# A change to a kernel

A Trainium2 kernel in raw Bass. Each change is traced through the code before it is run; then its result is given, and at the end why.

## The inputs

From the reference program:

~~~python
kernel_name = 'mk_prb_d2_jaxref_r4_c7d531'
~~~

The reference program's inputs, by name, type and shape:

~~~text
L0_attn_hidden_states: float32 [4, 1024, 256]
L0_attn_alpha: float32 [1, 1, 256]
L0_attn_fc_w: float32 [256, 256]
L0_attn_fc_b: float32 [256]
L0_attn_fc_r_w: float32 [256, 256]
L0_attn_fc_r_b: float32 [256]
L0_attn_fc_i_w: float32 [256, 256]
L0_attn_fc_i_b: float32 [256]
L0_attn_fc_gate_w: float32 [256, 256]
L0_attn_fc_gate_b: float32 [256]
L0_attn_norm_w: float32 [256]
L0_attn_norm2_w: float32 [256]
L0_attn_mlp_gate_w: float32 [768, 256]
L0_attn_mlp_gate_b: float32 [768]
L0_attn_mlp_fc_w: float32 [768, 256]
L0_attn_mlp_fc_b: float32 [768]
L0_attn_out_w: float32 [256, 768]
L0_attn_out_b: float32 [256]
L0_ffn_fast_b: float32 [16, 16]
L0_ffn_w_fc: float32 [1024, 256]
L0_ffn_w_proj: float32 [256, 1024]
L0_ffn_u: float32 [1024, 16]
L0_ffn_v: float32 [16, 256]
L0_ffn_gate: float32 []
L1_attn_norm_w: float32 [256]
L1_attn_skip_w: float32 [512, 256]
L1_attn_in_w: float32 [512, 256]
L1_attn_conv_w: float32 [512, 4]
L1_attn_conv_b: float32 [512]
L1_attn_wd1: float32 [64, 512]
L1_attn_wd2: float32 [512, 64]
L1_attn_wd2_b: float32 [512]
L1_attn_wB: float32 [16, 512]
L1_attn_wC: float32 [16, 512]
L1_attn_A_log: float32 [512, 16]
L1_attn_W_D: float32 [512]
L1_attn_out_w: float32 [256, 512]
L1_ffn_gate_w: float32 [256, 8]
L1_ffn_gate_b: float32 [8]
L1_ffn_w1: float32 [8, 256, 2048]
L1_ffn_b1: float32 [8, 2048]
L1_ffn_w2: float32 [8, 1024, 256]
L1_ffn_b2: float32 [8, 256]
~~~

## The kernel

This version passes the check below. Parts that the changes do not touch are left out, as marked.

~~~python
from contextlib import ExitStack
import concourse.bass as bass
from concourse import mybir
P = 128
F32 = mybir.dt.float32
BF16 = mybir.dt.bfloat16
I32 = mybir.dt.int32
U32 = mybir.dt.uint32
ALU = mybir.AluOpType
ACT = mybir.ActivationFunctionType
AX_X = mybir.AxisListType.X
NTOK = 4096
SEQ = 1024
D = 256
KD = D // P
T = 512
NCH = NTOK // T
CPS = SEQ // T
SUB = T // P
# ... lines 20 to 22 left out
KH = HID // P
# ... lines 24 to 27 left out
BANKS = 8
# ... lines 29 to 40 left out
def layer0(nc, dram):
    order = ([f"F{m}" for m in range(KH)] + ["MS"]
# ... lines 43 to 47 left out
    place = {g: (p % BANKS, p // BANKS) for p, g in enumerate(order)}
    with ExitStack() as ctx:
        def sb(name, shape, dt=F32):
            return ctx.enter_context(nc.sbuf_tensor(name, shape, dt))
        def sem(name):
            return ctx.enter_context(nc.semaphore(name))
# ... lines 54 to 59 left out
        vec = sb("vec", [P, NV0])
# ... lines 61 to 74 left out
        sp = sb("sp", [P, 3, KD])
# ... lines 76 to 84 left out
        x1p = sb("x1p", [P, SUB, D])
# ... lines 86 to 114 left out
        filled = [sem(f"filled{i}") for i in range(BANKS)]
        drained = [sem(f"drained{i}") for i in range(BANKS)]
# ... lines 117 to 133 left out
        s_carry = sem("s_carry")
# ... lines 135 to 144 left out
        def wait_filled(eng, g, c):
            b, i = place[g]
            eng.wait_ge(filled[b], c * uses + (uses + i + 1))
        def wait_drained(eng, g, c):
            b, i = place[g]
            eng.wait_ge(drained[b], c * uses + (uses + i + 1))
        def wait_bank(pe, g, c):
            b, i = place[g]
            pe.wait_ge(drained[b], c * uses + (uses + i))
# ... lines 154 to 168 left out
        def _(sp_):
# ... lines 170 to 186 left out
            for s in (x1p_out, xn1_out, xrT_out):
                sp_.wait_ge(s, 16 * NCH + 16)
        @block.gpsimd
        def _(pool):
# ... lines 191 to 196 left out
            def row_scales(sm, mvt, done, base, eps_rms):
                var = mvt[:, :, 1]
                pool.tensor_tensor(sm[:, 0], var, eps_ln[:], ALU.add).then_inc(done, 1)
# ... lines 200 to 202 left out
                pool.tensor_tensor(sm[:, 2], sm[:, 1], sm[:, 1], ALU.mult).then_inc(done, 1)
                pool.wait_ge(done, base + 3)
                pool.tensor_tensor(sm[:, 3], sm[:, 2], var, ALU.mult).then_inc(done, 1)
                pool.wait_ge(done, base + 4)
                pool.tensor_tensor(sm[:, 2], sm[:, 3], eps_rms[:], ALU.add).then_inc(done, 1)
# ... lines 208 to 210 left out
                pool.tensor_tensor(sm[:, 5], sm[:, 4], sm[:, 1], ALU.mult).then_inc(done, 1)
            pool.wait_ge(s_st, 9)
            row_scales(small, mv, s_pw, 0, eps_rms0)
            with pool.Fori(0, NCH) as c:
                pool.wait_ge(s_st, c * 9 + 18)
                row_scales(small, mv, s_pw, c * 7 + 7, eps_rms0)
                for m in range(KH):
                    wait_drained(pool, f"F{m}", c)
                    pool.tensor_tensor(fT[:, m], fT[:, m], fT[:, m], ALU.mult).then_inc(s_fsq, 1)
# ... lines 220 to 222 left out
        def _(act):
# ... lines 224 to 229 left out
            act.activation(sp[:, 2], sp[:, 1], ACT.Ln, bias=1.0).then_inc(s_prepa, 1)
            act.activation(mT[:, 0:2 * KD], w_f[:].rearrange("p k (a n) -> p (k a) n", n=T), ACT.Abs).then_inc(s_prepa, 1)
            act.activation(fT[:, 0:KH // 2], w_j[:].rearrange("p (k a) n -> p k (a n)", a=2), ACT.Abs).then_inc(s_prepa, 1)
            def project(c):
                for k in range(KD):
                    wait_filled(act, f"XT{k}", c)
                    inc_drained(act.activation(xnT[:, k], ps(f"XT{k}")[:], ACT.Copy), f"XT{k}")
                for name, dst, b, f in (("R", rT, "r_b", ACT.Sigmoid), ("I", iT, "i_b", ACT.Sigmoid),
                                        ("GA", gT, "gate_b", ACT.Gelu)):
                    for k in range(KD):
                        wait_filled(act, f"{name}{k}", c)
                        inc_drained(act.activation(dst[:, k], ps(f"{name}{k}")[:], f,
                                                   bias=vec[:, V0[b] + k:V0[b] + k + 1]), f"{name}{k}")
            act.wait_ge(s_prep, 1)
            project(-1)
            with act.Fori(0, NCH) as c:
# ... lines 246 to 253 left out
                for k in range(KD):
                    act.wait_ge(s_a2, c * KD + (k + 1))
                    act.activation(qT[:, k], qT[:, k], ACT.Sqrt, bias=1.0, scale=-1.0).then_inc(s_q, 1)
# ... lines 257 to 264 left out
                inc_drained(act.activation(rms[:], ps("MS")[:], ACT.Sqrt, bias=eps0[:, 0:1]), "MS")
                for m in range(KM):
# ... lines 267 to 270 left out
                    inc_drained(act.activation(mg[:, m % 2], ps(g)[:], ACT.Gelu,
                                               bias=vec[:, V0["mg_b"] + m:V0["mg_b"] + m + 1]), g)
                project(c)
                act.wait_ge(xrT_out, c * 16 + 16)
                for k in range(KD):
                    wait_filled(act, f"Q{k}", c)
                    inc_drained(act.activation(xr1T[:, k], ps(f"Q{k}")[:], ACT.Copy), f"Q{k}")
        @block.vector
        def _(dve):
# ... lines 280 to 282 left out
            def step(ins, then_wait=True):
                ins.then_inc(s_prep, 1)
# ... lines 285 to 318 left out
            def normalise(src, mvt, st, sm, c, s_stat, s_pow, s_out, dst_n, dst_r):
                for s in range(SUB):
                    dve.bn_stats(st[:, s], src[:, s]).then_inc(s_stat, 1)
# ... lines 322 to 326 left out
            def centre(src, mvt, sm, s_out, dst_n, dst_r):
                for s in range(SUB):
                    dve.tensor_scalar(dst_n[:, s], src[:, s], mvt[:, s, 0:1], sm[:, 1, s:s + 1],
                                      ALU.subtract, ALU.mult).then_inc(s_out, 1)
                    dve.tensor_scalar(dst_r[:, s], src[:, s], mvt[:, s, 0:1], sm[:, 5, s:s + 1],
                                      ALU.subtract, ALU.mult).then_inc(s_out, 1)
# ... lines 333 to 349 left out
            dve.sem_inc(s_scan, KD)
            dve.sem_inc(s_rinv, 1)
            dve.sem_inc(s_carry, 3)
            dve.sem_inc(xrT_out, 16)
            dve.sem_inc(x1p_out, 16)
            dve.sem_inc(xn1_out, 16)
            project(-1)
            dve.wait_ge(s_const, 9)
            with dve.Fori(0, NCH) as c:
                for k in range(KD):
                    dve.wait_ge(s_a, c * KD + (k + 1))
                    dve.tensor_tensor(qT[:, k], aT[:, k], aT[:, k], ALU.mult).then_inc(s_a2, 1)
                for k in range(KD):
                    dve.wait_ge(s_q, c * KD + (k + 1))
                    wait_drained(dve, f"H{k}", c - 1)
                    dve.tensor_tensor(tT[:, k], tT[:, k], qT[:, k], ALU.mult).then_inc(s_s, 1)
                for k in range(KD):
                    dve.wait_ge(s_s, c * KD + (k + 1))
                    dve.wait_ge(s_carry, c * 3 + 3)
                    dve.tensor_tensor_scan(oT[:, k], aT[:, k], tT[:, k], carry[:, k:k + 1],
                                           ALU.mult, ALU.add).then_inc(s_scan, 1)
                for k in range(KD):
                    dve.wait_ge(s_scan, c * KD + (KD + k + 1))
                    dve.tensor_scalar(carry[:, k:k + 1], oT[:, k, T - 1:T], keep[:, 0:1], None, ALU.mult).then_inc(s_carry, 1)
                dve.wait_ge(s_carry, c * 3 + 5)
                dve.tensor_scalar(keep[:], keep[:], -1.0, 1.0, ALU.mult, ALU.add).then_inc(s_carry, 1)
                for k in range(KD):
                    wait_drained(dve, f"GA{k}", c - 1)
                    dve.tensor_tensor(oT[:, k], oT[:, k], gT[:, k], ALU.mult).then_inc(s_og, 1)
                for k in range(KD):
                    dve.wait_ge(s_og, c * KD + (k + 1))
                    wait_drained(dve, f"XT{k}", c - 1)
                    dve.tensor_tensor(hs2[:, k], oT[:, k], xnT[:, k], ALU.add).then_inc(s_hs2, 1)
# ... lines 383 to 389 left out
                for k in range(KD):
                    dve.tensor_tensor(h2[:, k], hs2[:, k], rinv[:], ALU.mult).then_inc(s_h2, 1)
# ... lines 392 to 401 left out
                for j in range(2):
                    wait_filled(dve, f"O{j}", c)
                    inc_drained(dve.tensor_tensor(x1[:, 2 * j:2 * j + 2], ps(f"O{j}")[:].rearrange("p (s d) -> p s d", s=2),
                                                  xres[:, 2 * j:2 * j + 2], ALU.add), f"O{j}")
                wait_drained(dve, "O0", c)
                wait_drained(dve, "O1", c)
# ... lines 408 to 415 left out
                for s in range(SUB):
                    dve.tensor_tensor(x1p[:, s], x1[:, s], xn1[:, s], ALU.add).then_inc(s_l1, 1)
# ... lines 418 to 425 left out
        def _(pe):
            mm = pe.matmul
# ... lines 428 to 430 left out
            mm(bank[0][0:RANK, 0:D], low_b[:], low_v[:], start=True, stop=True).then_inc(p_prep, 1)
# ... lines 432 to 448 left out
            first = order.index("XT0")
            after = order.index("N0")
            for b in range(BANKS):
                skipped = sum(1 for p in range(first) if p % BANKS == b)
                pe.sem_inc(drained[b], skipped)
                pe.sem_inc(filled[b], skipped)
# ... lines 455 to 477 left out
            for p in range(after, len(order)):
                b = p % BANKS
                pe.wait_ge(drained[b], p // BANKS)
                pe.sem_inc(filled[b], 1)
                pe.sem_inc(drained[b], 1)
            with pe.Fori(0, NCH) as c:
# ... lines 484 to 496 left out
                for j in range(2):
                    wait_bank(pe, f"O{j}", c)
                    for s in (2 * j, 2 * j + 1):
# ... lines 500 to 502 left out
                        for k in range(KD):
                            mm(out[:, k * P:(k + 1) * P], hs2[:, k, cols], ident[:], start=False, stop=False,
                               skip_group_check=True)
# ... lines 506 to 509 left out
                        for m in range(KM):
                            if s == 0:
                                wait_drained(pe, f"MF{m}", c)
                            last = mm(out, mT[:, m, cols], w_o[:, m], start=False, stop=(s % 2 == 1 and m == KM - 1),
                                      skip_group_check=True)
# ... lines 515 to 522 left out
                for s in range(SUB):
                    for k in range(KD):
                        if s == 0:
                            wait_drained(pe, f"N{k}", c)
                        last = mm(ps("L")[:, s * 8:(s + 1) * 8], xn1T[:, k, s * P:(s + 1) * P], gw[:, k],
# ... lines 528 to 532 left out
KE = E_IN // P
NST = 16
DR = 64
TAPS = 4
PAD = TAPS - 1
NSEQ = NTOK // SEQ
V1 = {}
_at = 0
for _name, _n in (("norm_w", KD), ("conv_w", KE * TAPS), ("conv_b", KE), ("dt_b", KE), ("A_log", KE * NST),
                  ("W_D", KE)):
    V1[_name] = _at
    _at += _n
NV1 = _at
def mamba(nc, dram):
# ... lines 547 to 570 stand in the diff
        def sem(name):
            return ctx.enter_context(nc.semaphore("m_" + name))
        ybank = [ctx.enter_context(nc.psum_tensor(f"m_y{e}", [P, T], F32)) for e in range(KE)]
        ring = [ctx.enter_context(nc.psum_tensor(f"m_ring{i}", [P, T], F32)) for i in range(RING)]
        w_si = sb("w_si", [P, KD, 2 * E_IN])
        w_x = sb("w_x", [P, KE, DR + 2 * NST])
        w_dt = sb("w_dt", [DR, E_IN])
        w_out = sb("w_out", [P, KE, D])
        vec = sb("vec", [P, NV1])
        A = sb("A", [P, KE * NST])
        ident = sb("ident", [P, P])
        sel = sb("sel", [3 * 2 * NST, 2 * NST, P], BF16)
        xr = sb("xr", [P, KD, T])
        xpad = [sb(f"xpad{h}", [P, KE, PAD + T]) for h in range(2)]
        cv = sb("cv", [P, KE, T])
        xs = [sb(f"xs{h}", [P, KE, T]) for h in range(2)]
        sk = [sb(f"sk{h}", [P, KE, T]) for h in range(2)]
        dl = [sb(f"dl{h}", [P, KE, T]) for h in range(2)]
        ux = [sb(f"ux{h}", [P, KE, T]) for h in range(2)]
        bc3 = [sb(f"bc3{h}", [3 * 2 * NST, T], BF16) for h in range(2)]
        bcr = sb("bcr", [2 * NST, T])
        bc2 = sb("bc2", [2 * NST, T], BF16)
        dr = sb("dr", [DR, T])
# ... lines 594 to 596 left out
        bb = sb("bb", [P, 2, T])
        bx = sb("bx", [P, 2, KE, T])
        hh = sb("hh", [P, 1, KE, T])
        hc = sb("hc", [P, 2, KE, T])
        carry = sb("carry", [P, NST, KE])
        y1 = ez
        mo = sb("mo", [P, SUB, D])
        filled = [sem(f"filled{i}") for i in range(RING)]
# ... lines 605 to 615 stand in the diff
            p = place[kind][g]
            if kind == "first":
                return p % RING, p // RING
            return (lead + p) % RING, i * (per // RING) + (lead + p) // RING
        def bank_of(g, at):
            return (place[at[0]][g] + (0 if at[0] == "first" else lead)) % RING
        def wait_filled(eng, g, at):
            b, k = spot(g, at)
            eng.wait_ge(filled[b], k + 1)
        def wait_drained(eng, g, at):
            b, k = spot(g, at)
            eng.wait_ge(drained[b], k + 1)
        def wait_bank(pe, g, at):
            b, k = spot(g, at)
            if not (isinstance(k, int) and k == 0):
                pe.wait_ge(drained[b], k)
        def inc(ins, sems, g, at):
            ins.then_inc(sems[bank_of(g, at)], 1)
# ... lines 634 to 661 stand in the diff
        def _(sp):
            sp.dma_start(xr[:], dram["xrT"][0:P]).then_inc(xr_in, 16)
            for dst, src in w_loads:
                sp.dma_start(dst[:], src).then_inc(w_in, 16)
            def ahead_of(at, q, h, slots):
                if 6 in slots:
# ... lines 668 to 679 stand in the diff
            pool.memset(sel[:], 0.0).then_inc(s_sel, 1)
            pool.memset(xpad[0][:, :, 0:PAD], 0.0).then_inc(s_pad, 1)
            for j in range(3):
                pool.wait_ge(s_sel, j + 1)
# ... lines 684 to 689 stand in the diff
                    pool.wait_ge(s_ux, i * 1 + 1)
                pool.wait_ge(s_scan, i * (NST * KE) + (8 + KE * (n - 1)))
                pool.tensor_tensor(bx[:, n % 2], ux[h][:], bb[:, n % 2:n % 2 + 1, :].to_broadcast([P, KE, T]),
                                   ALU.mult).then_inc(s_bx, 1)
            program(pool, lambda *_: None, step, lambda *_: None)
        @block.scalar
        def _(act):
            act.wait_ge(w_in, 16 * len(w_loads))
            act.activation(A[:], vec[:, V1["A_log"]:V1["A_log"] + KE * NST], ACT.Exp).then_inc(s_prep, 1)
            act.sem_inc(mo_out, 16)
            def b_row(i, n, at):
                wait_filled(act, f"B{n}", at)
                act.wait_ge(s_bx, i * NST + (n + 1))
                inc(act.activation(bb[:, n % 2], tile_of(f"B{n}", at)[:], ACT.Copy), drained, f"B{n}", at)
            def decays(i, h, n):
                if n == 0:
                    act.wait_ge(s_dl, i * 3 + 3)
                    act.wait_ge(s_A, 1)
                act.wait_ge(s_scan, i * (NST * KE) + (8 + KE * (n - 1)))
                for e in range(KE):
                    act.activation(dA[:, n % 2, e], dl[h][:, e], ACT.Exp,
# ... lines 711 to 741 stand in the diff
                        act.activation(ez[:], ez[:], ACT.Exp, scale=-1.0).then_inc(s_ez, 1)
                    if n == 12:
                        act.wait_ge(s_dl, q * 3 + 1)
                        act.activation(cv[:], cv[:], ACT.Ln).then_inc(s_ln, 1)
            def step(at, i, h, n, last):
                for g, of_next in spread_at(n):
                    if g[0] == "B" and not (last and of_next):
                        b_row(i + 1 if of_next else i, int(g[1:]), at)
                if n < NST - 1:
# ... lines 751 to 762 stand in the diff
                if at[0] == "first":
                    b_row(0, 0, START)
                    b_row(0, 1, START)
                    decays(0, 0, 0)
            program(act, ahead_first, step, end)
        @block.vector
        def _(dve):
            dve.wait_ge(s_prep, 1)
            dve.tensor_scalar(A[:], A[:], -1.0, None, ALU.mult).then_inc(s_A, 1)
            for k in range(KD):
# ... lines 773 to 784 stand in the diff
                            dve.tensor_copy(xpad[1][:, e, 0:PAD], xpad[0][:, e, T:T + PAD]).then_inc(s_pad, 1)
                            dve.wait_ge(s_pad, (q - 1) * 2 + (e + 2))
                        wait_drained(dve, f"IN{e}", at)
                        dve.tensor_scalar(cv[:, e], xpad[h][:, e, 0:T], w[0], vec[:, V1["conv_b"] + e:V1["conv_b"] + e + 1],
                                          ALU.mult, ALU.add).then_inc(s_conv, 1)
                        for k in range(1, TAPS):
# ... lines 791 to 797 stand in the diff
                        dve.sem_inc(s_bcd, 1)
                        wait_drained(dve, "BC", at)
# ... lines 800 to 806 stand in the diff
                        dve.scalar_tensor_tensor(out=ez[:], in0=cv[:], scalar=-1.0, in1=ez[:], op0=ALU.add,
                                                 op1=ALU.subtract).then_inc(s_dl, 1)
                    if n == 13:
                        dve.wait_ge(s_ln, q + 1)
                        dve.tensor_tensor(ez[:], cv[:], ez[:], ALU.subtract).then_inc(s_dl, 1)
                        dve.wait_ge(s_dl, q * 3 + 2)
                        dve.scalar_tensor_tensor(out=dl[h][:], in0=z[:], scalar=0.0, in1=ez[:], op0=ALU.max,
# ... lines 814 to 825 stand in the diff
                    dve.wait_ge(s_carry, i * (NST // 2) + n)
# ... lines 827 to 836 stand in the diff
                inc(dve.tensor_tensor(hc[:, n % 2], hh[:, 0],
                                      tile_of(f"C{n}", here)[:].rearrange("p (o t) -> p o t", o=1).to_broadcast([P, KE, T]),
# ... lines 839 to 853 stand in the diff
            mm = pe.matmul
            pe.wait_ge(w_in, 16 * len(w_loads))
            pe.wait_ge(s_prep, 1 + KD)
            pe.wait_ge(s_id, 2)
            pe.wait_ge(s_sel, 4)
            pe.sem_inc(s_y, 2)
            def spread(g, q, h, at):
                n = int(g[1:]) + (NST if g[0] == "C" else 0)
                wait_bank(pe, g, at)
                if g == "B0":
# ... lines 864 to 870 stand in the diff
                        out = tile_of(g, at)
                        if g[:2] in ("IN", "SK"):
                            e = int(g[2:])
                            if g == "IN0":
                                pe.wait_ge(xr_in, q * 16 + 16)
                            col = (E_IN if g[:2] == "IN" else 0) + e * P
# ... lines 877 to 883 stand in the diff
                                          start=(e == 0), stop=(e == KE - 1))
                        else:
                            e = int(g[2:])
# ... lines 887 to 894 stand in the diff
                        wait_bank(pe, g, at)
                        pe.sem_inc(filled[bank_of(g, at)], 1)
                        pe.sem_inc(drained[bank_of(g, at)], 1)
            def step(at, i, h, n, last):
                for g, of_next in spread_at(n):
                    if not of_next:
# ... lines 901 to 906 stand in the diff
                    pe.wait_ge(s_yf, i * KE + KE)
# ... lines 908 to 923 stand in the diff
FF = 1024
KF = FF // P
NJ = NTOK // P
NPICK = TOPK * NJ
S = 256
NT_NEED = (NTOK * TOPK + NE * (S - 1)) // S
NT = NT_NEED + NT_NEED % 2
NSLOT = NT * S
TMAX = NTOK // S
def routing(nc, dram):
    with ExitStack() as ctx:
        def sb(name, shape, dt=F32):
            return ctx.enter_context(nc.sbuf_tensor("r_" + name, shape, dt))
        def sem(name):
            return ctx.enter_context(nc.semaphore("r_" + name))
        ps_before = ctx.enter_context(nc.psum_tensor("r_ps_before", [P, NPICK * NE], F32))
        ps_total = ctx.enter_context(nc.psum_tensor("r_ps_total", [P, NPICK * NE], F32))
        rows = sb("rows", [P, NJ, D])
        zero = sb("zero", [P, 8 * D])
        lg = sb("lg", [P, NJ, NE])
        m8 = sb("m8", [P, NJ, 8])
        i8 = sb("i8", [P, NJ, 8], U32)
        pick = sb("pick", [P, TOPK, NJ])
        oh = sb("oh", [P, NPICK, NE])
        wts = sb("wts", [P, TOPK, NJ])
        ex = sb("ex", [P, 3, NJ])
# ... lines 950 to 961 left out
        before = sb("before", [P, NPICK, NE])
# ... lines 963 to 968 left out
        s_c, s_z, s_d, s_ex, s_mm, s_sc, s_out = (sem("c"), sem("z"), sem("d"), sem("ex"), sem("mm"), sem("sc"),
# ... lines 970 to 972 left out
        def _(pool):
# ... lines 974 to 984 left out
            pool.wait_ge(zero_out, 16 * (NSLOT // (8 * P)))
            pool.wait_ge(rows_in, 16)
            pool.wait_ge(s_d, D_STEPS)
            for a in range(NPICK):
                pool.indirect_dma_start(dram["xg"][:, :], bass.IndirectOffsetOnAxis(ap=dst[:, a:a + 1], axis=0),
                                        rows[:, a % NJ, :], None).then_inc(s_sc, 16)
            pool.wait_ge(s_sc, 16 * NPICK)
        @block.sync
        def _(sp):
            sp.dma_start(lg[:], dram["logits"]).then_inc(lg_in, 16)
# ... lines 995 to 1005 left out
        def _(act):
            act.wait_ge(s_d, 2 * NJ + 1)
            act.activation(ex[:, 1], ex[:, 0], ACT.Exp).then_inc(s_ex, 1)
        @block.tensor
        def _(pe):
            pe.wait_ge(s_c, 5)
            pe.wait_ge(s_d, 2 * NJ + 1 + 1 + 1)
# ... lines 1013 to 1016 left out
        def _(dve):
            n = [0]
            def step(ins, wait=True):
                ins.then_inc(s_d, 1)
# ... lines 1021 to 1028 left out
            dve.wait_ge(s_d, NJ)
# ... lines 1030 to 1064 left out
def experts(nc, dram):
    with ExitStack() as ctx:
        def sb(name, shape, dt=F32):
            return ctx.enter_context(nc.sbuf_tensor("e_" + name, shape, dt))
        def sem(name):
            return ctx.enter_context(nc.semaphore("e_" + name))
        NS = S // P
# ... lines 1072 to 1082 left out
        xg = [sb(f"xg{i}", [P, NS, D]) for i in range(2)]
# ... lines 1084 to 1091 left out
        s_turn, s_xT, s_h, s_sg, s_ac, s_o, s_y = (sem("turn"), sem("xT"), sem("h"), sem("sg"), sem("ac"), sem("o"),
# ... lines 1093 to 1099 left out
        def _(sp):
            sp.dma_start(tex[:], dram["tex"]).then_inc(tex_in, 16)
            sp.wait_ge(tex_in, 16)
            def load(t, i):
# ... lines 1104 to 1106 left out
                sp.dma_start(xg[i][:], dram["xg"][bass.ds(t * S, S), :].rearrange("(s p) d -> p s d", p=P)).then_inc(x_in[i], 16)
# ... lines 1108 to 1111 left out
            def store(t, i):
                sp.wait_ge(s_y, t + 3)
# ... lines 1114 to 1125 left out
        def _(act):
            for i in range(2):
                act.sem_inc(y_out[i], 16)
            with act.Fori(0, NT // 2) as g:
                for i in range(2):
                    t = g * 2 + i
                    act.wait_ge(s_turn, t + 1)
                    act.activation(xT[i][:], turned[i][:], ACT.Copy).then_inc(s_xT, 1)
                    for m in range(KF):
# ... lines 1135 to 1138 left out
                        act.activation(sg[:, m % 2], hbank[m % HR][:, 1], ACT.Silu,
                                       bias=b1[i][:, KF + m:KF + m + 1]).then_inc(s_sg, 1)
                    act.wait_ge(s_o, t + 3)
                    act.wait_ge(y_out[i], g * 16 + 16)
                    act.activation(yo[i][:], obank[i][:], ACT.Copy).then_inc(s_y, 1)
        @block.vector
        def _(dve):
            dve.sem_inc(s_ac, 2)
            dve.sem_inc(s_o, 2)
            dve.sem_inc(s_y, 2)
            with dve.Fori(0, NT // 2) as g:
                for i in range(2):
                    t = g * 2 + i
                    for m in range(KF):
# ... lines 1153 to 1155 left out
                        dve.scalar_tensor_tensor(out=ac[i][:, m], in0=hbank[m % HR][:, 0], scalar=b1[i][:, m:m + 1],
                                                 in1=sg[:, m % 2], op0=ALU.add, op1=ALU.mult).then_inc(s_ac, 1)
        @block.tensor
        def _(pe):
            mm = pe.matmul
# ... lines 1161 to 1167 left out
            def tile(t, g, i, nxt):
# ... lines 1169 to 1180 left out
                pe.wait_ge(s_y, t + 1)
                for s in range(NS):
                    mm(obank[i][:, s], ones[:], b2[i][:], start=(s == 0), stop=False, skip_group_check=True)
                for m in range(KF):
                    pe.wait_ge(s_ac, t * KF + (2 + m + 1))
                    for s in range(NS):
                        last = mm(obank[i][:, s], ac[i][:, m, s * P:(s + 1) * P], w2[i][:, m], start=False,
                                  stop=(m == KF - 1 and s == NS - 1), skip_group_check=True)
# ... lines 1189 to 1195 left out
def combine(nc, dram, out):
    with ExitStack() as ctx:
        def sb(name, shape, dt=F32):
            return ctx.enter_context(nc.sbuf_tensor("c_" + name, shape, dt))
        def sem(name):
            return ctx.enter_context(nc.semaphore("c_" + name))
# ... lines 1202 to 1204 left out
        xa = sb("xa", [P, NJ, D])
        mo = sb("mo", [P, NJ, D])
        small_in, y_in, out_done = sem("small_in"), sem("y_in"), sem("out_done")
        x_in = [sem(f"x_in{i}") for i in range(NCH)]
        s_add, s_y1, s_y2 = sem("add"), sem("y1"), sem("y2")
        yj = [sem(f"yj{i}") for i in range(NCH)]
        block = ctx.enter_context(nc.Block())
        @block.sync
        def _(sp):
# ... lines 1214 to 1220 stand in the diff
                sp.dma_start(out[c * T:(c + 1) * T, :].rearrange("(s p) d -> p s d", p=P), xa[:, c * SUB:(c + 1) * SUB]).then_inc(out_done, 16)
            sp.wait_ge(out_done, 16 * NCH)
        @block.gpsimd
        def _(pool):
            pool.wait_ge(small_in, 32)
            for c in range(NCH):
                for j in range(c * SUB, (c + 1) * SUB):
                    for k in range(TOPK):
                        a = k * NJ + j
# ... lines 1230 to 1232 left out
        def _(dve):
            dve.wait_ge(small_in, 32)
            for c in range(NCH):
                cs = slice(c * SUB, (c + 1) * SUB)
                dve.wait_ge(x_in[c], 32)
                dve.tensor_tensor(xa[:, cs], xa[:, cs], mo[:, cs], ALU.add).then_inc(s_add, 1)
                dve.wait_ge(s_add, c + 1)
                dve.wait_ge(yj[c], 16 * SUB * TOPK)
                for k, done in ((0, s_y1), (1, s_y2)):
                    for j in range(c * SUB, (c + 1) * SUB):
                        a = k * NJ + j
                        if k == 1:
                            dve.wait_ge(s_y1, j + 1)
                        dve.scalar_tensor_tensor(out=xa[:, j], in0=ya[:, a], scalar=wts[:, a:a + 1], in1=xa[:, j],
                                                 op0=ALU.mult, op1=ALU.add).then_inc(done, 1)
def kernel(**inputs):
# ... lines 1249 to 1260 left out
    arrays = {
# ... lines 1262 to 1270 left out
        "gate_b": x("gate_b").reshape(1, NE),
# ... lines 1272 to 1279 left out
        "w_out": blocks(m("out_w").T),
        "vec1": np.concatenate([cols(v) for v in (m("norm_w"), m("conv_w"), m("conv_b"), m("wd2_b"), m("A_log"), m("W_D"))], axis=1),
        "w1": np.ascontiguousarray(x("w1").reshape(NE, KD, P, 2 * FF).transpose(0, 2, 1, 3).reshape(NE * P, KD, 2 * FF)),
        "w2": np.ascontiguousarray(x("w2").reshape(NE, KF, P, D).transpose(0, 2, 1, 3).reshape(NE * P, KF, D)),
        "b1": np.ascontiguousarray(x("b1").reshape(NE, 2 * KF, P).transpose(0, 2, 1).reshape(NE * P, 2 * KF)),
        "b2": x("b2"),
    }
    nc = bacc.Bacc("TRN2", target_bir_lowering=False, num_devices=1)
    dram = {n: nc.dram_tensor("in_" + n, v.shape, F32, kind="ExternalInput").ap() for n, v in arrays.items()}
    out = nc.dram_tensor("out", (NTOK, D), F32, kind="ExternalOutput").ap()
    program(nc, dram, out)
    r = run_bass_kernel_spmd(nc, [{"in_" + n: v for n, v in arrays.items()}], core_ids=[0])
    return r.results[0]["out"].reshape(NTOK // SEQ, SEQ, D)
# ... lines 1293 to 1299 stand in the diff
    layer0(nc, dram)
    routing(nc, dram)
    mamba(nc, dram)
    experts(nc, dram)
    combine(nc, dram, out)
~~~

## The check

Each version is built for the chip and then run in the instruction-level simulator with its race detector on. The run must end, and the outputs must be finite and agree with the reference within bounds. A version can fail by a data race, a semaphore race, a deadlock, NaN or inf, wrong values, a read of memory that it has not written, or a refusal by the build. The simulator fills memory that was never written with NaN and refuses most reads of bytes that still belong to an earlier tile.

## Change 1, to the kernel above

~~~diff
--- before.py
+++ after.py
@@ -547,24 +547,27 @@
     RING = 4
     ahead = {n: [] for n in range(NST)}
     for e in range(KE):
-        ahead[e].append(f"IN{e}")
-        ahead[5].append(f"SK{e}")
-    ahead[7] = ["BC", "DR"]
-    ahead[9] = [f"DT{e}" for e in range(KE)]
+        ahead[2 + e].append(f"IN{e}")
+        ahead[3 + e].append(f"SK{e}")
+        ahead[10 + e // 2].append(f"DT{e}")
+    ahead[8] = ["BC"]
+    ahead[9] = ["DR"]
     def spread_at(n):
         return [(f"B{(n + 2) % NST}", n + 2 >= NST), (f"C{(n + 1) % NST}", n + 1 >= NST)]
     def listing(last):
         order = []
         for n in range(NST):
+            order += [g for g, of_next in spread_at(n) if not (last and of_next)]
+            if n < 2:
+                order += [f"O{n}"]
             if not last:
                 order += ahead[n]
-            order += [g for g, of_next in spread_at(n) if not (last and of_next)]
-        return order + ["O0", "O1"]
-    first = [g for n in range(NST) for g in ahead[n]] + ["B0", "C15", "B1", "C0", "O0", "O1"]
+        return order + (["Z0", "Z1"] if last else [])
+    first = [g for n in range(NST) for g in ahead[n]] + ["B0", "C15", "B1", "C0"]
     place = {"first": {g: p for p, g in enumerate(first)}, "body": {g: p for p, g in enumerate(listing(False))},
              "last": {g: p for p, g in enumerate(listing(True))}}
     lead, per = len(first), len(listing(False))
-    assert per % RING == 0 and (lead + place["body"]["O1"] - per) == place["first"]["O1"]
+    assert per % RING == 0 and all(lead + place["body"][g] - per == place["first"][g] for g in ("B0", "C15", "B1", "C0"))
     with ExitStack() as ctx:
         def sb(name, shape, dt=F32):
             return ctx.enter_context(nc.sbuf_tensor("m_" + name, shape, dt))
@@ -605,11 +608,11 @@
         drained = [sem(f"drained{i}") for i in range(RING)]
         w_in, xr_in, mo_out = sem("w_in"), sem("xr_in"), sem("mo_out")
         s_id, s_sel, s_pad, s_prep, s_A = sem("s_id"), sem("s_sel"), sem("s_pad"), sem("s_prep"), sem("s_A")
-        s_conv, s_xs, s_bca, s_bcd = sem("s_conv"), sem("s_xs"), sem("s_bca"), sem("s_bcd")
+        s_conv, s_xs, s_sk, s_bca, s_bcd = sem("s_conv"), sem("s_xs"), sem("s_sk"), sem("s_bca"), sem("s_bcd")
         s_abs, s_ez, s_w, s_ln, s_dl, s_ux = (sem("s_abs"), sem("s_ez"), sem("s_w"), sem("s_ln"), sem("s_dl"),
                                               sem("s_ux"))
         s_exp, s_bx, s_scan, s_carry, s_y = sem("s_exp"), sem("s_bx"), sem("s_scan"), sem("s_carry"), sem("s_y")
-        s_yf, s_y2 = sem("s_yf"), sem("s_y2")
+        s_yf, s_y2, s_zero = sem("s_yf"), sem("s_y2"), sem("s_zero")
         block = ctx.enter_context(nc.Block())
         def spot(g, at):
             kind, i, h = at
@@ -634,28 +637,27 @@
         def tile_of(g, at):
             return ring[bank_of(g, at)]
         START = ("first", -1, 1)
+        def before(at):
+            return ("body", at[1] - 1, 1 - at[2])
         def at_of(at, g):
-            kind, i, h = at
-            if g not in ("B0", "B1", "C0"):
-                return at
-            if isinstance(i, int) and i == 0:
-                return START
-            return ("body", i - 1, 1 - h)
+            return before(at) if g in ("B0", "B1", "C0") else at
         def program(eng, ahead_of, step, end):
             ahead_of(START, 0, 0, range(NST))
             def chunk(i, h, last):
                 at = ("last" if last else "body", i, h)
-                nxt = None if last else (i + 1, 1 - h)
                 for n in range(NST):
-                    if nxt:
-                        ahead_of(at, nxt[0], nxt[1], [n])
                     step(at, i, h, n, last)
-                end(at, i, h)
+                    if n < 2:
+                        end(at, i, 1 - h, f"O{n}")
+                    if not last:
+                        ahead_of(at, i + 1, 1 - h, [n])
             with eng.Fori(0, NSEQ - 1) as b:
                 chunk(b * 2, 0, False)
                 chunk(b * 2 + 1, 1, False)
             chunk(2 * NSEQ - 2, 0, False)
             chunk(2 * NSEQ - 1, 1, True)
+            for g in ("Z0", "Z1"):
+                end(("last", 2 * NSEQ - 1, 1), 2 * NSEQ, 1, g)
         w_loads = [(w_si, dram["w_si"]), (w_x, dram["w_x"]), (w_dt, dram["w_dt"]), (w_out, dram["w_out"]),
                    (vec, dram["vec1"])]
         @block.sync
@@ -668,12 +670,14 @@
                     if not (isinstance(q, int) and q == 2 * NSEQ - 1):
                         wait_filled(sp, "SK3", at)
                         sp.dma_start(xr[:], dram["xrT"][bass.ds((q + 1) * P, P), :, :]).then_inc(xr_in, 16)
-            def end(at, i, h):
-                wait_drained(sp, "O0", at)
-                wait_drained(sp, "O1", at)
+            def end(at, i, h, g):
+                if g[1] == "0":
+                    return
+                wait_drained(sp, g[0] + "0", at)
+                wait_drained(sp, g, at)
                 sp.dma_start(dram["mo"][bass.ds(i * T, T), :].rearrange("(s p) d -> p s d", p=P), mo[:]).then_inc(mo_out, 16)
             program(sp, ahead_of, lambda *_: None, end)
-            sp.wait_ge(mo_out, 16 * NCH + 16)
+            sp.wait_ge(mo_out, 16 * (NCH + 1) + 16)
         @block.gpsimd
         def _(pool):
             identity(pool, ident, s_id)
@@ -684,6 +688,8 @@
                 pool.affine_select(out=sel[:], in_=sel[:], compare_op=ALU.not_equal, fill=1.0, base=-2 * NST * j,
                                    pattern=[[-1, 2 * NST], [0, P]], channel_multiplier=1).then_inc(s_sel, 1)
             pool.sem_inc(s_bx, 2)
+            pool.memset(xs[1][:], 0.0).then_inc(s_zero, 1)
+            pool.memset(sk[1][:], 0.0).then_inc(s_zero, 1)
             def step(at, i, h, n, last):
                 wait_drained(pool, f"B{n}", at_of(at, f"B{n}"))
                 if n == 0:
@@ -711,31 +717,35 @@
                                    scale=A[:, e * NST + n:e * NST + n + 1]).then_inc(s_exp, 1)
             def ahead_of(at, q, h, slots):
                 for n in slots:
-                    if n < KE:
-                        e = n
-                        wait_filled(act, f"IN{e}", at)
-                        inc(act.activation(xpad[h][:, e, PAD:PAD + T], tile_of(f"IN{e}", at)[:], ACT.Copy), drained, f"IN{e}", at)
-                    if n == 5:
-                        for e in range(KE):
-                            act.wait_ge(s_conv, q * (KE * TAPS) + ((e + 1) * TAPS))
-                            act.activation(xs[h][:, e], cv[:, e], ACT.Silu).then_inc(s_xs, 1)
-                        for e in range(KE):
-                            wait_filled(act, f"SK{e}", at)
-                            inc(act.activation(sk[h][:, e], tile_of(f"SK{e}", at)[:], ACT.Silu), drained, f"SK{e}", at)
+                    for g in ahead[n]:
+                        if g in ("BC", "DR"):
+                            continue
+                        e = int(g[2:])
+                        wait_filled(act, g, at)
+                        if g[:2] == "IN":
+                            ins = act.activation(xpad[h][:, e, PAD:PAD + T], tile_of(g, at)[:], ACT.Copy)
+                        elif g[:2] == "SK":
+                            if e == 0 and at[0] != "first":
+                                act.wait_ge(s_y2, q)
+                            ins = act.activation(sk[h][:, e], tile_of(g, at)[:], ACT.Copy)
+                        else:
+                            ins = act.activation(z[:, e], tile_of(g, at)[:], ACT.Identity,
+                                                 bias=vec[:, V1["dt_b"] + e:V1["dt_b"] + e + 1])
+                        inc(ins, drained, g, at)
                     if n == 7:
+                        wait_drained(act, "SK3", at)
+                        act.wait_ge(s_conv, q * (KE * TAPS) + (KE * TAPS))
+                        act.activation(xs[h][:], cv[:], ACT.Silu).then_inc(s_xs, 1)
+                        act.activation(sk[h][:], sk[h][:], ACT.Silu).then_inc(s_sk, 1)
+                    if n == 8:
                         wait_filled(act, "BC", at)
                         act.activation(bc3[h][0:2 * NST, :], tile_of("BC", at)[0:2 * NST, :], ACT.Copy).then_inc(s_bca, 1)
+                    if n == 9:
                         wait_filled(act, "DR", at)
                         inc(act.activation(dr[:], tile_of("DR", at)[0:DR, :], ACT.Copy), drained, "DR", at)
-                    if n == 8:
                         act.wait_ge(s_bcd, q * 3 + 2)
                         act.activation(bc3[h][2 * NST:4 * NST, :], bc2[:], ACT.Copy).then_inc(s_bca, 1)
-                    if n == 9:
-                        for e in range(KE):
-                            wait_filled(act, f"DT{e}", at)
-                            inc(act.activation(z[:, e], tile_of(f"DT{e}", at)[:], ACT.Identity,
-                                               bias=vec[:, V1["dt_b"] + e:V1["dt_b"] + e + 1]), drained, f"DT{e}", at)
-                    if n == 10:
+                    if n == 11:
                         wait_drained(act, f"DT{KE - 1}", at)
                         act.activation(ez[:], z[:], ACT.Abs).then_inc(s_abs, 1)
                         act.wait_ge(s_abs, q + 1)
@@ -751,12 +761,13 @@
                     decays(i, h, n + 1)
                 elif not last:
                     decays(i + 1, 1 - h, 0)
-            def end(at, i, h):
-                act.wait_ge(mo_out, i * 16 + 16)
-                for j in range(2):
-                    wait_filled(act, f"O{j}", at)
-                    inc(act.activation(mo[:, 2 * j:2 * j + 2], tile_of(f"O{j}", at)[:].rearrange("p (s d) -> p s d", s=2),
-                                       ACT.Copy), drained, f"O{j}", at)
+            def end(at, i, h, g):
+                j = int(g[1])
+                if j == 0:
+                    act.wait_ge(mo_out, i * 16 + 16)
+                wait_filled(act, g, at)
+                inc(act.activation(mo[:, 2 * j:2 * j + 2], tile_of(g, at)[:].rearrange("p (s d) -> p s d", s=2),
+                                   ACT.Copy), drained, g, at)
             ahead0 = ahead_of
             def ahead_first(at, q, h, slots):
                 ahead0(at, q, h, slots)
@@ -773,12 +784,14 @@
                 dve.tensor_scalar(w_si[:, k], w_si[:, k], vec[:, V1["norm_w"] + k:V1["norm_w"] + k + 1], None,
                                   ALU.mult).then_inc(s_prep, 1)
             dve.sem_inc(s_scan, 8)
-            dve.sem_inc(s_yf, KE)
+            for e in range(KE):
+                dve.memset(ybank[e][:], 0.0).then_inc(s_zero, 1)
+            dve.wait_ge(s_zero, 2 + KE)
             dve.wait_ge(s_pad, 1)
             def ahead_of(at, q, h, slots):
                 for n in slots:
-                    if 1 <= n < KE + 1:
-                        e = n - 1
+                    if 3 <= n < KE + 3:
+                        e = n - 3
                         w = [vec[:, V1["conv_w"] + e * TAPS + k:V1["conv_w"] + e * TAPS + k + 1] for k in range(TAPS)]
                         base = q * (KE * TAPS) + e * TAPS
                         if h == 1:
@@ -791,7 +804,7 @@
                             dve.wait_ge(s_conv, base + k)
                             dve.scalar_tensor_tensor(out=cv[:, e], in0=xpad[h][:, e, k:k + T], scalar=w[k], in1=cv[:, e],
                                                      op0=ALU.mult, op1=ALU.add).then_inc(s_conv, 1)
-                    if n == 7:
+                    if n == 8:
                         dve.wait_ge(s_bca, q * 2 + 1)
                         inc(dve.tensor_tensor(bcr[:], tile_of("BC", at)[0:2 * NST, :], bc3[h][0:2 * NST, :], ALU.subtract),
                             drained, "BC", at)
@@ -800,7 +813,7 @@
                         dve.tensor_copy(bc2[:], bcr[:]).then_inc(s_bcd, 1)
                         dve.wait_ge(s_bcd, q * 3 + 2)
                         dve.tensor_tensor(bc3[h][4 * NST:6 * NST, :], bcr[:], bc2[:], ALU.subtract).then_inc(s_bcd, 1)
-                    if n == 11:
+                    if n == 12:
                         dve.wait_ge(s_ez, q + 1)
                         dve.tensor_scalar(cv[:], ez[:], 1.0, None, ALU.add).then_inc(s_w, 1)
                         dve.wait_ge(s_w, q + 1)
@@ -814,12 +827,20 @@
                                                  op1=ALU.add).then_inc(s_dl, 1)
                     if n == 14:
                         dve.wait_ge(s_dl, q * 3 + 3)
-                        dve.wait_ge(s_xs, q * KE + KE)
+                        dve.wait_ge(s_xs, q + 1)
                         dve.tensor_tensor(ux[h][:], dl[h][:], xs[h][:], ALU.mult).then_inc(s_ux, 1)
+            def finish(i, h):
+                dve.wait_ge(s_y, i * NST + 2)
+                for e in range(KE):
+                    dve.scalar_tensor_tensor(out=y1[:, e], in0=xs[h][:, e], scalar=vec[:, V1["W_D"] + e:V1["W_D"] + e + 1],
+                                             in1=ybank[e][:], op0=ALU.mult, op1=ALU.add).then_inc(s_yf, 1)
+                dve.wait_ge(s_yf, i * KE + KE)
+                dve.wait_ge(s_sk, i + 1)
+                dve.tensor_tensor(y1[:], y1[:], sk[h][:], ALU.mult).then_inc(s_y2, 1)
             def step(at, i, h, n, last):
                 here = at_of(at, f"C{n}")
                 if n == 0:
-                    dve.wait_ge(s_yf, i * KE + KE)
+                    wait_drained(dve, f"C{NST - 1}", before(at))
                 else:
                     wait_drained(dve, f"C{n - 1}", at_of(at, f"C{n - 1}"))
                 if h == 0 and n > 0:
@@ -827,10 +848,12 @@
                 dve.wait_ge(s_bx, i * NST + (2 + n + 1))
                 for e in range(KE):
                     dve.wait_ge(s_exp, i * (NST * KE) + (KE * n + e + 1))
-                    if h == 1 and e == 0:
-                        dve.wait_ge(s_carry, (i - 1) * (NST // 2) + (n + 1))
+                    if h == 1 and n == 0 and e == 0:
+                        dve.wait_ge(s_carry, (i - 1) * (NST // 2) + NST)
                     dve.tensor_tensor_scan(hh[:, 0, e], dA[:, n % 2, e], bx[:, n % 2, e],
                                            0.0 if h == 0 else carry[:, n, e:e + 1], ALU.mult, ALU.add).then_inc(s_scan, 1)
+                if n == 0:
+                    finish(i, 1 - h)
                 wait_filled(dve, f"C{n}", here)
                 dve.wait_ge(s_scan, i * (NST * KE) + (8 + KE * (n + 1)))
                 dve.wait_ge(s_y, i * NST + (n + 1))
@@ -839,15 +862,9 @@
                                       ALU.mult), drained, f"C{n}", here)
                 if h == 0:
                     dve.tensor_copy(carry[:, n, :], hh[:, 0, :, T - 1]).then_inc(s_carry, 1)
-            def end(at, i, h):
-                dve.wait_ge(s_y, i * NST + (2 + NST))
-                wait_filled(dve, "O1", at_of(at, "C0"))
-                for e in range(KE):
-                    dve.scalar_tensor_tensor(out=y1[:, e], in0=xs[h][:, e], scalar=vec[:, V1["W_D"] + e:V1["W_D"] + e + 1],
-                                             in1=ybank[e][:], op0=ALU.mult, op1=ALU.add).then_inc(s_yf, 1)
-                for e in range(KE):
-                    dve.wait_ge(s_yf, i * KE + (KE + e + 1))
-                    dve.tensor_tensor(y1[:, e], y1[:, e], sk[h][:, e], ALU.mult).then_inc(s_y2, 1)
+            def end(at, i, h, g):
+                if g == "Z0":
+                    finish(i, h)
             program(dve, ahead_of, step, end)
         @block.tensor
         def _(pe):
@@ -864,7 +881,7 @@
                     pe.wait_ge(s_bca, q * 2 + 2)
                     pe.wait_ge(s_bcd, q * 3 + 3)
                 inc(mm(tile_of(g, at)[:], sel[:, n, :], bc3[h][:], start=True, stop=True), filled, g, at)
-            def ahead_of(at, q, h, slots):
+            def pieces(at, q, h, slots):
                 for n in slots:
                     for g in ahead[n]:
                         wait_bank(pe, g, at)
@@ -877,7 +894,7 @@
                             for k in range(KD):
                                 last = mm(out[:], w_si[:, k, col:col + P], xr[:, k], start=(k == 0), stop=(k == KD - 1))
                         elif g in ("BC", "DR"):
-                            pe.wait_ge(s_xs, q * KE + KE)
+                            pe.wait_ge(s_xs, q + 1)
                             cols = slice(0, 2 * NST) if g == "BC" else slice(2 * NST, 2 * NST + DR)
                             for e in range(KE):
                                 last = mm(out[0:cols.stop - cols.start, :], w_x[:, e, cols], xs[h][:, e],
@@ -887,8 +904,10 @@
                             wait_drained(pe, "DR", at)
                             last = mm(out[:], w_dt[:, e * P:(e + 1) * P], dr[:], start=True, stop=True)
                         inc(last, filled, g, at)
+            def ahead_of(at, q, h, slots):
                 if at[0] == "first":
-                    for g in first[-6:]:
+                    pieces(at, q, h, slots)
+                    for g in first[-4:]:
                         if g in ("B0", "B1", "C0"):
                             spread(g, q, h, at)
                             continue
@@ -901,6 +920,10 @@
                         spread(g, i, h, at)
                     elif not last:
                         spread(g, i + 1, 1 - h, at)
+                if n < 2:
+                    out_rows(at, i, f"O{n}")
+                if not last:
+                    pieces(at, i + 1, 1 - h, [n])
                 here = at_of(at, f"C{n}")
                 wait_drained(pe, f"C{n}", here)
                 if n == 0:
@@ -908,16 +931,20 @@
                 for e in range(KE):
                     last_mm = mm(ybank[e][:], ident[:], hc[:, n % 2, e], start=(n == 0), stop=(n == NST - 1))
                 last_mm.then_inc(s_y, 1)
-            def end(at, i, h):
-                pe.wait_ge(s_y2, i * KE + KE)
-                for j in range(2):
-                    wait_bank(pe, f"O{j}", at)
-                    for s in (2 * j, 2 * j + 1):
-                        for e in range(KE):
-                            last = mm(tile_of(f"O{j}", at)[:, (s % 2) * D:(s % 2 + 1) * D], y1[:, e, s * P:(s + 1) * P],
-                                      w_out[:, e], start=(e == 0 and s % 2 == 0), stop=(e == KE - 1 and s % 2 == 1),
-                                      skip_group_check=True)
-                    inc(last, filled, f"O{j}", at)
+            def out_rows(at, i, g):
+                j = int(g[1])
+                if j == 0:
+                    pe.wait_ge(s_y2, i + 1)
+                wait_bank(pe, g, at)
+                for s in (2 * j, 2 * j + 1):
+                    for e in range(KE):
+                        last = mm(tile_of(g, at)[:, (s % 2) * D:(s % 2 + 1) * D], y1[:, e, s * P:(s + 1) * P],
+                                  w_out[:, e], start=(e == 0 and s % 2 == 0), stop=(e == KE - 1 and s % 2 == 1),
+                                  skip_group_check=True)
+                inc(last, filled, g, at)
+            def end(at, i, h, g):
+                if g[0] == "Z":
+                    out_rows(at, i, g)
             program(pe, ahead_of, step, end)
 NE = 8
 TOPK = 2
@@ -1214,7 +1241,7 @@
             sp.dma_start(dst[:], dram["dst"]).then_inc(small_in, 16)
             sp.dma_start(wts[:], dram["wts"]).then_inc(small_in, 16)
             for c in range(NCH):
-                for tile, src in ((xa, dram["x1p"]), (mo, dram["mo"])):
+                for tile, src in ((xa, dram["x1p"]), (mo, dram["mo"][T:, :])):
                     sp.dma_start(tile[:, c * SUB:(c + 1) * SUB], src[c * T:(c + 1) * T, :].rearrange("(s p) d -> p s d", p=P)).then_inc(x_in[c], 16)
             for c in range(NCH):
                 sp.wait_ge(s_y2, (c + 1) * SUB)
@@ -1293,7 +1320,7 @@
 def program(nc, dram, out):
     dram = dict(dram)
     for name, shape, dt in (("x1p", (NTOK, D), F32), ("xn1", (NTOK, D), F32), ("xrT", (NCH * P, KD, T), F32),
-                            ("logits", (P, NJ, NE), F32), ("mo", (NTOK, D), F32), ("xg", (NSLOT, D), F32),
+                            ("logits", (P, NJ, NE), F32), ("mo", (T + NTOK, D), F32), ("xg", (NSLOT, D), F32),
                             ("yg", (NSLOT, D), F32), ("dst", (P, NPICK), I32), ("tex", (1, NT), I32),
                             ("wts", (P, NPICK), F32)):
         dram[name] = nc.dram_tensor("scratch_" + name, shape, dt, kind="Internal").ap()
~~~

### Trace

1. Hunks in order.
 - Listing hunk: `ahead` slots, `listing`, `first`, the assert. Ring positions of IN, SK, BC, DR, DT, O0, O1 move; Z0, Z1 are added to the last chunk.
 - Semaphores: `s_sk` and `s_zero` are new.
 - `at_of`/`before`/`program`: `end` is called per group after steps 0 and 1 with `(at, i, 1 - h)`; `ahead_of` follows `step`; Z0 and Z1 are called last with `2 * NSEQ`.
 - SP: `mo` is stored per group; the final `mo_out` wait is one store higher.
 - Pool: memsets of `xs[1]`, `sk[1]` with `s_zero`.
 - ACT: `ahead_of` is regrouped; one Silu each for `xs[h]` and `sk[h]`; `s_xs` now counts by one, `s_sk` by one.
 - ACT `end`: one O group per call.
 - DVE: `ybank` memsets; conv slots 3..6; BC at 8; slot 12; `finish`; waits on `s_y`, `s_yf`, `s_sk`; at h = 1 the `s_carry` wait only at n = 0.
 - PE: `pieces`, `out_rows`, O issued in steps 0 and 1.
 - combine/program: `mo` gains T rows in front, read from row T.

2. Ring positions. `SK3` being a group, and `IN{KE-1}` drained into four banks, fit KE = 4. The body holds 32 B/C groups, 2 O and 14 ahead groups: 48, and 48 % 4 = 0. `first` has 14 + 4 = 18. The body's tail is B0 (44), C15 (45), B1 (46), C0 (47), and 18 + 44 - 48 = 14 = B0's place in `first`. The assert holds.

3. Does `before(at)` work for chunk 0, giving i = -1? For C15: bank 63 % 4 = 3, k = -12 + 63 // 4 = 3. In `first`, C15 is at 15: bank 3, k = 3. They agree, so `drained[3] >= 4` is met by the PE's dummy `sem_inc`.

4. Can the PE stall in its own order? Step 0 is B2 (p0), C1 (p1), O0 (p2); O0's bank was last B1's, drained by ACT. Step 1 is B3, C2, O1 (p5), whose bank was C1's. DVE drains C1 in its step 1, which needs `s_y >= i*16 + 2`, met by earlier PE steps. In step 2, IN0 (p8) needs C2 drained; DVE step 2 needs `s_y >= i*16 + 3`, given by PE step 0. Step 3's IN1 (p11) needs C3, which needs PE step 1. Step 10's DT0 (p34) needs C10, needing `s_y` from PE step 8. No cycle in the ring.

5. The delayed output. In chunk i, `finish(i, 1 - h)` runs after the n = 0 scans. It waits `s_y >= i * NST + 2`: the printed `pe.sem_inc(s_y, 2)` plus 16 per finished chunk meets it exactly. In chunk 0 it reads `ybank`, zeroed by DVE, and `xs[1]`, `sk[1]`, zeroed by Pool, all behind `dve.wait_ge(s_zero, 2 + KE)`, the sum of both engines' six increments. No unwritten bytes there.

6. Might PE overwrite `ybank` while `finish` reads it? PE's n = 0 keeps `pe.wait_ge(s_yf, i * KE + KE)`. With the initial KE increment removed, that value is reached only by chunk i's own `finish`. It orders the read before the `start=True` matmul.

7. `y1 = ez`: does ACT's `ez` Abs in slot 11 hit rows PE still reads? ACT waits for O1 filled in its own `end` at n = 1 of the same chunk, so PE's reads are over. In the START pass DVE's last `ez` read is behind `s_dl >= 3` at slot 14, before `finish(0, 1)` writes it.

8. `xs[1 - h]` and `sk[1 - h]` are rewritten in chunk i for q = i + 1. For `sk`, `act.wait_ge(s_y2, q)` asks i + 1, given by `finish` of chunk i. For `xs`, slot 7 follows ACT's wait on O1, which PE issues after `s_y2`. Ordered.

9. `s_carry` at h = 1, n = 0: `(i - 1) * 8 + 16` = 16b + 16, all 16 copies of the preceding chunk. Later n need no wait of their own.

10. `mo`: stores for i = 0..7 and 8, nine in all; the wait is 16·9 + 16, with ACT's initial 16. Rows 8·512..4608 fit T + NTOK = 4608. Row block 0 is the dummy and combine skips it.

11. `s_sk`, counted in full. The name is new, so untouched lines cannot name it. The only increment is `act.activation(sk[h][:], sk[h][:], ACT.Silu).then_inc(s_sk, 1)`, at n == 7 of ACT's `ahead_of`. That runs once for START (q = 0) and once per non-last chunk. NSEQ = 4096 / 1024 = 4: `Fori(0, 3)` gives chunks 0..5, then chunk 6 is non-last, giving q = 1..7. Chunk 7 is last and skips `ahead_of`. Total: 8.

12. The waits: `dve.wait_ge(s_sk, i + 1)` in `finish`. Chunk 0 asks 1 (q = 0 done in START). Chunk 3 asks 4, after q = 3 in chunk 2. Chunk 7 asks 8, met by q = 7 in chunk 6. All pass, although chunk i only needs i.

13. Then `program` calls `end(("last", 2 * NSEQ - 1, 1), 2 * NSEQ, 1, g)`. DVE's `end` for Z0 calls `finish(8, 1)`. `s_y >= 130` is met (2 + 128), and `s_yf >= 36` is met by its own increments. Then `s_sk >= 9` is asked, with 8 ever given. Is there some other source, such as the zeroing of `sk[1]`? That increments `s_zero`, and no `sem_inc(s_sk, ...)` is among the added lines. DVE never passes.

14. What hangs behind it: the `s_y2` increment does not come, PE's `out_rows` for Z0 waits `s_y2 >= 9`, ACT waits for Z0 filled, and SP waits for Z1 drained and for `mo_out`. The block never ends.

15. Remaining places. The in-place Silu of `sk[h]` waits for SK3 drained on ACT itself; the Trainium skill's PSUM page describes ScalarE's queue as strict FIFO, and every copy is ahead of that one. The `ybank` memset is fp32 by VectorE, a legal PSUM write by the same page. PSUM still has four `ybank` and four `ring` banks.

16. Weighing: the ring, the shared `ez`/`y1` buffer and the zero start all close. The one fault is certain on every schedule: the final `finish` waits for a ninth `s_sk` increment when only eight are made. No earlier race appears in the printed lines. The forecast is a hang at the end of the mamba block.

Verdict before the run: it deadlocks (chance of passing: 3 in 100).

### Result

The version deadlocked.

~~~text
DeadlockException: Deadlock detected!
simulate(): machine quiescent with 8 timeline(s) still parked — deadlock:
  The program has branches, so an instruction said to be still to come may never run.
  Core 0: DVE is stuck at I-4686 (TensorTensor, kernel.py:839): m_s_sk (Sem174) is 8 and must be >= 9. Everything found on this core that adds to it has run; ACT I-2725 (Activation, kernel.py:739) is the last in program order.
  Core 0: SP is stuck at I-1631 (EventSemaphore, just before kernel.py:678): m_drained1 (Sem161) is 96 and must be >= 97. ACT I-2936 (Activation, kernel.py:769) would add 1, but ACT is stuck at it.
  Core 0: PL is stuck at I-5697 (EventSemaphore, just before kernel.py:37): barrier_Pool_Activation_PE_DVE_SP_gather (Sem96) is 0 and must be >= 4. SP I-5694 (Drain, just before kernel.py:1128) would add 1, but comes 3 instructions after I-1631, where SP is stuck; 11 more instructions would add to it.
  Core 0: PE is stuck at I-5665 (EventSemaphore, just before kernel.py:941): m_s_y2 (Sem189) is 8 and must be >= 9. DVE I-4686 (TensorTensor, kernel.py:839) would add 1, but DVE is stuck at it.
  Core 0: ACT is stuck at I-2936 (Activation, kernel.py:769): m_filled1 (Sem157) is 96 and must be >= 97. PE I-5673 (Matmult, kernel.py:941) would add 1, but comes 8 instructions after I-5665, where PE is stuck.
~~~

## Trying a fix

Step 13 found this fault. `m_s_sk` is 8 and DVE asks 9 in `finish(8, 1)`, with every addition already run. A repair can ask for the previous chunk's gate: `i` increments, as step 12 notes. An extra increment would merely hide the wrong count.

~~~diff
--- before.py
+++ after.py
@@ -836,5 +836,5 @@
                                              in1=ybank[e][:], op0=ALU.mult, op1=ALU.add).then_inc(s_yf, 1)
                 dve.wait_ge(s_yf, i * KE + KE)
-                dve.wait_ge(s_sk, i + 1)
+                dve.wait_ge(s_sk, i)
                 dve.tensor_tensor(y1[:], y1[:], sk[h][:], ALU.mult).then_inc(s_y2, 1)
             def step(at, i, h, n, last):
~~~

The waits become 0 to 8 against eight increments, and the last is met by q = 7. Chunk 0 needs none because `s_zero` orders the zeroed `sk[1]`; chunk i reads the gate of q = i - 1. Z0 then releases `s_y2` 9, Z1 and the ninth store. The new risks are a wait for zero and a tail that never ran; its counts `s_yf` 36, `s_y` 130 and `mo_out` 160 close, so both weigh little. Chance of passing: 90 in 100.

The patched version passed the check.

The run confirms in the simulator, not on a chip, that the lowered wait ends the block with right values; no smaller part was tested alone. The patch cures the fault and gives up no overlap. One sentence is false: "An extra increment would merely hide the wrong count." One priming `act.sem_inc(s_sk, 1)` would leave every call needing the same number of real Silu increments as the patch does. The words "a tail that never ran" are too strong as well: DVE stood at the wait for `s_sk`, so it was already past the `s_y` and `s_yf` waits of `finish(8, 1)`. No other printed place needs mending.

## Why change 1 failed

A wait above the total of a semaphore's increments never ends, as the code's counts and the message show. Before the change DVE's `end` read `sk[h]` in its own chunk, had no count of the gate, and no call ran beyond the last chunk. A chip would hang too; the Trainium skill's page on debugging hangs names unsatisfiable semaphore waits as a cause.

The trace in hindsight. The forecast of the trace was right, and for the real cause. Steps 11 to 13 decided it. Step 14's chain matches the message for PE and ACT.

Steps 1, 2, 4 and 14 each hold a false detail, and none of them changes the verdict. Step 1 says that `mo` is stored per group, but SP's `end` returns when `g[1] == "0"` and stores once per pair. Step 2 speaks of an IN group "drained into four banks", but each group has one ring bank, which `bank_of` picks, and ACT drains it from there; its KE = 4 and its counts stand. Step 4 puts IN1 at p11, but `ahead[3]` lists SK0 before IN1, so p11, which needs C3 drained, is SK0; IN1 is p12, whose bank was IN0's. Step 14 has SP waiting for Z1, but it stops earlier, at Z0's drain.

Recounted, 48 body groups, 18 in `first`, `s_y >= 130`, `s_yf >= 36` and nine `mo` stores all hold. Step 12's remark that "chunk i only needs i" is the threshold that the patched version uses.

The stop at Z0 supports the conclusions of steps 4 and 9 for that run. Step 4 tried only some groups. The patched version's pass supports the remaining steps in the simulator only.

To carry over. When a pipelined stage is delayed by one chunk and runs once on zeroed buffers, count each semaphore's total increments against the wait of the extra last call; where one falls short, add an increment or lower the wait, and check that every call still waits for the real increments that its data need.
